# A change to a kernel

A Trainium2 kernel in Tile for eight cores. Each change is traced through the code before it is run; then its result is given, and at the end why.

## The inputs

From the reference program:

~~~python
kernel_name = 'mk_sandwich_d1_jaxref_r4_9863d5'
~~~

The reference program's inputs, by name, type and shape, before any split over the cores:

~~~text
L0_attn_hidden_states: bfloat16 [2, 2048, 1024]
L0_attn_w_qkv: bfloat16 [1536, 1024]
L0_attn_b_qkv: bfloat16 [1536]
L0_attn_w_dense: bfloat16 [1024, 1024]
L0_attn_b_dense: bfloat16 [1024]
L0_ffn_W_base: bfloat16 [1024, 1024]
L0_ffn_b_base: bfloat16 [1024]
L0_ffn_W_router: bfloat16 [8, 1024]
L0_ffn_A: bfloat16 [8, 16, 1024]
L0_ffn_B: bfloat16 [8, 1024, 16]
~~~

## The kernel

This version passes the check below. Parts that the changes do not touch are left out, as marked.

~~~python
import functools
import itertools
import numpy as np
import ml_dtypes
from concourse import mybir
import concourse.bass as bass
from concourse.masks import make_identity
ACT = mybir.ActivationFunctionType
ALU = mybir.AluOpType
F32 = mybir.dt.float32
BF = mybir.dt.bfloat16
ALL8 = ("core_a", "core_b", "hbm")
EPS = 1e-5
SM_SCALE = 1.0 / 32.0
PACE = 0.54
AHEAD = 8
WARM = 0.35
SAFE_LO, SAFE_HI = 1e-25, 1e25
def input_shard_spec():
    return {
        "L0_attn_hidden_states": ("core_a", None, None),
        "L0_attn_w_qkv": (None, ALL8),
        "L0_attn_w_dense": (None, ("core_a", "core_b")),
        "L0_ffn_W_base": (None, ALL8),
        "L0_ffn_W_router": (None, ALL8),
        "L0_ffn_A": (None, None, ALL8),
        "L0_ffn_B": (None, ALL8, None),
    }
def _rope_table():
    inv = (1.0 / 1000000.0 ** (np.arange(0, 32, 2, dtype=np.float32) / 32)).astype(np.float32)
    d = np.arange(128) % 32
    tab = np.zeros((4, 128, 2, 512), np.float32)
    for c in range(4):
        tok = ((4 * np.arange(8)[:, None] + c) * 64 + np.arange(64)[None, :]).reshape(-1).astype(np.float32)
        ang = (tok[None, :] * inv[d % 16][:, None]).astype(np.float32)
        tab[c, :, 0] = np.cos(ang)
        tab[c, :, 1] = np.where(d < 16, -1.0, 1.0)[:, None] * np.sin(ang)
    return tab.reshape(4, 128, 2, 4, 128).transpose(0, 1, 3, 2, 4).astype(ml_dtypes.bfloat16)
def _consts():
    t = np.zeros((128, 320), np.float32)
    for k in range(128):
        t[k, k] = 1.0
        t[k, 128 + (k ^ 16)] = 1.0
        t[k, 256 + k % 64 + 1 : 320] = -1e30
    return t.astype(ml_dtypes.bfloat16)
def _select():
    t = np.zeros((16, 8, 128), np.float32)
    for g in range(8):
        t[g, g] = 1.0
        t[8 + g, g] = 1.0
    return t.astype(ml_dtypes.bfloat16)
def kernel(tc, ins, outs):
# ... lines 53 to 59 left out
    G = [list(range(8))]
# ... lines 61 to 69 left out
    VG = nc.dram_tensor("vgather", [8, 9, 64, 264], BF)
    OB = [nc.dram_tensor("ogather%d" % t, [8, 128, 1024], BF) for t in range(2)]
    OA = [nc.dram_tensor("oagain%d" % t, [8, 128, 1024], BF) for t in range(4)]
    with (
        tc.tile_pool(name="const", bufs=1) as cst,
        tc.tile_pool(name="wts", bufs=1) as wts,
        tc.tile_pool(name="work", bufs=2) as wk,
        tc.tile_pool(name="pp", bufs=6) as ppool,
        tc.tile_pool(name="small", bufs=3) as sm,
        tc.tile_pool(name="psS", bufs=2, space=bass.MemoryType.PSUM) as psS,
        tc.tile_pool(name="psV", bufs=2, space=bass.MemoryType.PSUM) as psV,
        tc.tile_pool(name="psO", bufs=1, space=bass.MemoryType.PSUM) as psO,
    ):
        WKV = wts.tile([128, 8, 512], BF, name="WKV")
        WQ = wts.tile([128, 8, 1024], BF, name="WQ")
        WD = wts.tile([128, 8, 1024], BF, name="WD")
        WF = wts.tile([128, 8, 1288], BF, name="WF")
        KG = wts.tile([128, 72, 2, 64], BF, name="KG")
        KGv = KG[:].rearrange("p (r b) h k -> p r b (h k)", r=8)
        FL = wts.tile([128, 8, 16], BF, name="FL")
        shared = [WKV[:], WQ[:], WD[:], WF[:], KG[:], FL[:], VG[:]] + [o[:] for o in OB + OA]
        with tc.collective(replica_groups=G, shared_outs=shared, sems=22) as cc:
            sems = list(cc.sems)
            def bcast(dst, src, pattern, *acq):
                s = sems.pop(0)
                inc = cc.remote_dma_broadcast_einops(dst, src, remote_sem=s, repeat=pattern)
                cc.wait_inc(s, inc, acquire=list(acq))
            warm_in = cst.tile([1, 8], F32, name="warm_in")
            ctab = cst.tile([128, 320], BF, name="ctab")
            ident, perm, cmask = ctab[:, 0:128], ctab[:, 128:256], ctab[:, 256:320]
            w_nat = wts.tile([96, 16, 128], BF, tag="nat", name="w_nat")
# ... lines 101 to 106 left out
            xt = wts.tile([128, 4, 1024], BF, name="xt")
            xv = x_in[0].rearrange("(t jj c i) f -> c jj i t f", c=4, i=64, jj=2)
            def load_x(lo, hi):
                for jj in range(2):
                    nc.sync.dma_start(
                        out=xt[jj * 64 : jj * 64 + 64, lo:hi, :],
                        in_=xv[bass.ds(c_sp, 1), jj, :, lo:hi].rearrange("c i t f -> (c i) t f"),
                    )
            zero = cst.tile([64, 264], BF, name="zero")
# ... lines 116 to 119 left out
            brow = cst.tile([12, 128], BF, name="brow")
# ... lines 121 to 123 left out
            bv = cst.tile([1, 256], BF, name="bv")
# ... lines 125 to 128 left out
            ones1 = cst.tile([1, 128], BF, name="ones1")
            nc.gpsimd.memset(ones1[:], 1.0)
            onesb = cst.tile([128, 128], BF, name="onesb")
            nc.gpsimd.memset(onesb[:], 1.0)
            euler = cst.tile([128, 1], F32, name="euler")
            nc.gpsimd.memset(euler[:], float(np.e))
            mhalf = cst.tile([128, 1], F32, name="mhalf")
            nc.gpsimd.memset(mhalf[:], -0.5)
            iota8 = cst.tile([128, 8], F32, name="iota8")
# ... lines 138 to 140 left out
            def banks(*tags):
                turn = itertools.cycle(tags)
                def get(dt_, n):
                    tag = next(turn)
                    t_ = (psV if tag == "acc" else psO).tile([128, 512], F32, tag=tag, name="p_" + tag)
                    return t_[:].bitcast(dt_)[:, :n] if dt_ != F32 else t_[:, :n]
                get.skip = lambda: next(turn)
                return get
            bank_a, bank_b, bank_all = banks("oA"), banks("oB"), banks("oA", "oB", "acc", "acc")
            def stage(n):
                return wk.tile([128, 1288], BF, tag="stage", name="stage", bufs=3)[:, :n]
            order = tc.manual_schedule()
            order.__enter__()
            def warm(n, pool=psV, tag="acc"):
                ps = pool.tile([128, 512 if pool is psV else 1024], F32, tag=tag, name="warm")
                for _ in range(n):
                    nc.tensor.matmul(ps[:, 0:320], lhsT=ident, rhs=ctab[:], start=True, stop=True)
            ptw = [None, None]
            for e in (1, 0):
                ptw[e] = psS.tile([128, 1024], F32, tag="S", name="ptw")[:].bitcast(BF)[:, 0:1024]
# ... lines 161 to 175 left out
            rope = cst.tile([128, 4, 2, 128], BF, name="rope")
            def load_rope(lo, hi):
                nc.sync.dma_start(
                    out=rope[:, lo:hi], in_=rope_dram[bass.ds(c_sp, 1), :, lo:hi].rearrange("c p t s i -> (c p) t s i")
                )
            def behind(src_, *dsts):
                for dst in dsts:
                    nc.vector.tensor_scalar(out=dst, in0=src_, scalar1=0.0, scalar2=None, op0=ALU.mult)
# ... lines 184 to 186 left out
            biasT = cst.tile([128, 10], F32, name="biasT")
# ... lines 188 to 196 left out
            def rstd_of(mv):
                r = sm.tile([128, 1], F32, tag="rstd", name="rstd")
                ve = sm.tile([128, 1], F32, tag="ve", name="ve")
                nc.vector.tensor_scalar(out=ve[:], in0=mv[:, 1:2], scalar1=EPS, scalar2=None, op0=ALU.add)
                nc.gpsimd.tensor_tensor(out=r[:], in0=ve[:], in1=mhalf[:], op=ALU.pow)
                return r
            def stats():
                return sm.tile([128, 2, 6], F32, tag="st", name="st")
            def moments(st):
                mv = sm.tile([128, 2], F32, tag="mv", name="mv")
                nc.vector.bn_aggr(out=mv[:], in_=st[:].rearrange("p a b -> p (a b)"))
                return mv[:, 0:1], rstd_of(mv)
            def scaled(dst, src, mr):
                nc.vector.tensor_scalar(
                    out=dst, in0=src, scalar1=mr[0], scalar2=mr[1][:], op0=ALU.subtract, op1=ALU.mult
                )
            def half(n):
                return slice(n * 512, n * 512 + 512)
            def transposed(dst, src, pt, act=False):
                for n in range(2):
                    for k in range(4 * n, 4 * n + 4):
                        nc.tensor.transpose(pt[:, k * 128 : k * 128 + 128], src[:, k * 128 : k * 128 + 128], ident)
                    if act:
                        d = dst[:, 4 * n : 4 * n + 4].rearrange("p k c -> p (k c)")
                        if n == 0:
                            nc.scalar.copy(out=d, in_=pt[:, half(n)])
                        else:
                            nc.vector.tensor_copy(out=d, in_=pt[:, half(n)])
                if not act:
                    nc.vector.tensor_copy(out=dst.rearrange("p k c -> p (k c)"), in_=pt)
            class Rope:
                def __init__(self, dst3, ps, bias_cols, nblk, t, act):
                    self.dst3, self.ps, self.nblk, self.t = dst3, ps, nblk, t
                    self.qb = wk.tile([128, 512], BF, tag="qb", name="qb")[:, : 128 * nblk]
# ... lines 231 to 243 left out
                def blocks(self, a):
                    return a.rearrange("p (b t) -> p b t", b=self.nblk)
                def turn(self):
                    nblk = self.nblk
                    qs = wk.tile([128, 512], BF, tag="qs", name="qs", bufs=1)[:, : 128 * nblk]
                    nc.vector.stream_shuffle(out=qs, in_=self.qb, mask=[d ^ 16 for d in range(32)])
                    t1 = wk.tile([128, 512], BF, tag="t1", name="t1", bufs=1)[:, : 128 * nblk]
                    t2 = wk.tile([128, 512], BF, tag="t2", name="t2", bufs=1)[:, : 128 * nblk]
                    cos = rope[:, self.t, 0].unsqueeze(1).broadcast_to([128, nblk, 128])
                    sin = rope[:, self.t, 1].unsqueeze(1).broadcast_to([128, nblk, 128])
                    nc.vector.tensor_tensor(out=self.blocks(t1), in0=self.blocks(self.qb), in1=cos, op=ALU.mult)
                    nc.vector.tensor_tensor(out=self.blocks(t2), in0=self.blocks(qs), in1=sin, op=ALU.mult)
                    four = lambda a: a.rearrange("p (b j q) -> p b j q", b=nblk, j=2)
                    nc.vector.tensor_tensor(out=self.dst3, in0=four(t1), in1=four(t2), op=ALU.add)
# ... lines 258 to 269 left out
            KX = wts.tile([128, 2, 2, 64], BF, name="KX")
            VX56 = wts.tile([128, 264], BF, name="VX56")
            VX7 = wts.tile([128, 264], BF, name="VX7")
            def norm_stats(t):
                st = stats()
                for n in range(2):
                    nc.vector.bn_stats(out=st[:, n, :], in_=xt[:, t, half(n)])
                return moments(st)
            def norm_scale(t, mr):
                xn = wk.tile([128, 1024], BF, tag="xnx", name="xnx", bufs=1)
                scaled(xn[:], xt[:, t, :], mr)
                return xn
            def norm_turn(t, xn, ps, act=False):
                xT = wts.tile([128, 8, 128], BF, name="xnT%d" % t)
                transposed(xT[:], xn[:], ps(BF, 1024), act)
                xnT[t] = xT
            def piece(t, ps, act=False):
# ... lines 287 to 298 left out
                kown = wk.tile([128, 2, 2, 64], BF, tag="kown", name="kown")
# ... lines 300 to 317 left out
                vown = wk.tile([128, 8, 33], BF, tag="vown", name="vown")
# ... lines 319 to 331 left out
            def gather_k(t):
                kd = wts.tile([128, 2, 2, 4, 64], BF, name="Kd%d" % t)
                for r in range(4):
                    nc.vector.tensor_copy(out=kd[:, :, :, r, :], in_=KG[:, bass.ds(src_dv[r] + 2 * t, 2)])
                for i in range(2):
                    Kd[2 * t + i] = kd[:, i]
                if t < 2:
                    nc.vector.tensor_copy(
                        out=KX[:, :, t, :],
                        in_=KG[:, bass.ds((b4_dv + 3) * 9 + 2 + 2 * t, 1)].rearrange("p b h k -> p (b h) k"),
                    )
            def gather_v(t):
                vd = wts.tile([128, 2, 2, 264], BF, name="Vd%d" % t)
# ... lines 345 to 357 left out
            bd_b = cst.tile([128, 1024], BF, name="bd_b")
            bb_b = cst.tile([128, 1024], BF, name="bb_b")
            nat = {}
            def load_tail():
                both = wts.tile([128, 2, 1024], BF, tag="nat", name="both")
# ... lines 363 to 371 left out
                a_nat = nat["a_nat"] = wts.tile([128, 128], BF, name="a_nat")
                nc.sync.dma_start(out=a_nat[:], in_=A_in[:, :, :].rearrange("e r d -> (e r) d"))
                r_nat = nat["r_nat"] = wts.tile([8, 128], BF, name="r_nat")
                nc.sync.dma_start(out=r_nat[:], in_=W_router[:, :])
                bb_nat = nat["bb_nat"] = wts.tile([128, 8, 16], BF, name="bb_nat")
# ... lines 377 to 379 left out
            def tail_weights(ps):
# ... lines 381 to 383 left out
                for n in range(8):
                    nc.tensor.transpose(
                        pt[:, n * 128 : n * 128 + 128], wd_nat[:, n].rearrange("p k d -> p (k d)"), ident
                    )
                nc.vector.tensor_copy(out=md, in_=pt)
# ... lines 389 to 393 left out
                for n in range(8):
                    nc.tensor.transpose(pt[:, n * 128 : n * 128 + 128], wb_nat[:, n], ident)
                nc.vector.tensor_copy(out=mf[:, 0:1024], in_=pt)
                yield 0.5
                pt = ps(BF, 1024)
                nc.tensor.transpose(pt[:, 0:128], a_nat[:], ident)
                nc.tensor.transpose(pt[:, 128:136], r_nat[:], ident[0:8, 0:8])
                nc.tensor.transpose(pt[:, 136:264], bb_nat[:].rearrange("p e r -> p (e r)"), ident)
                nc.vector.tensor_copy(out=mf[:, 1024:1288], in_=pt[:, 0:264])
                yield 0.2
                bcast(WF[:], mf, "R p f -> S p R f", WF[:])
            QT = [wts.tile([128, 2, 2, 4, 64], BF, name="QT%d" % t) for t in range(4)]
            def project_half(t, h, ps, act=False):
                bank = ps(F32, 512)
                for blk in range(4):
                    c0 = (h * 4 + blk) * 128
                    for k in range(8):
                        nc.tensor.matmul(
                            bank[:, blk * 128 : blk * 128 + 128],
                            lhsT=WQ[:, k, c0 : c0 + 128],
                            rhs=xnT[t][:, k, :],
                            start=(k == 0),
                            stop=(k == 7),
                        )
                    yield 0.53
                turn = Rope(QT[t][:, :, h].rearrange("p j b q -> p b j q"), bank, biasT[:, 4 * h : 4 * h + 4], 4, t, act)
                turn.turn()
                turned.add((t, h))
            PX = [wts.tile([128, 1024], BF, name="PX%d" % u) for u in range(2)]
            REC = wts.tile([128, 16, 8], F32, name="REC")
            ctxT = {}
            def attention(slots, maxima=None):
                todo = []
                step = 0
                def flush(upto):
                    while todo and todo[0][0] <= upto:
                        todo.pop(0)[1]()
                for j in slots:
                    t, jj = j // 2, j % 2
                    if jj == 0:
                        ctxT[t] = wk.tile([128, 8, 128], BF, tag="ctxT", name="ctxT", bufs=4)
                    yield ("slot", j)
                    mrow = maxima(j) if maxima is not None else None
                    for u in range(2):
                        tiles = [(j, 0), (j, 1)] + [(i, a) for i in range(max(0, j - 3), j) for a in range(2)]
                        if j == 5 or j == 7:
                            tiles.append("x")
                        if j == 6:
                            tiles.append("x6")
                        grp = Group(j, u, len(tiles))
                        diag = None
                        for n, tl in enumerate(tiles):
                            if tl == "x6" and mrow is None:
                                part = (PX[u][64:128], VX56[64:128])
                            else:
                                part = scores(j, u, tl, mrow)
                                step += 1
                            last = n == len(tiles) - 1
                            if n == 0:
                                diag = part
                            else:
                                todo.append((step + 2, functools.partial(grp.weigh, *part)))
                            if last:
                                todo.append((step + 2, functools.partial(grp.weigh, *diag)))
                                todo.append((step + 2, grp.normalise))
                                todo.append((step + (4 if u and jj else 6), grp.transpose))
                            if mrow is not None or tl != "x6" and step % 2 == 0:
                                yield None
                                flush(step)
                                grp.pad()
                flush(step + 9)
            def scores(j, u, tl, mrow):
                t, jj = j // 2, j % 2
                q = QT[t]
                S = psS.tile([128, 1024], F32, tag="S", name="S")
                krows = slice(0, 128)
                if mrow is not None and tl == "x" and j == 5:
                    krows = slice(0, 64)
                elif tl == "x6":
                    krows = slice(64, 128)
                for h in range(2):
                    for bk in range(2):
                        r = 2 * u + bk
                        rows, low = slice(32 * r, 32 * r + 32), slice(32 * r, 32 * r + 16)
                        o = S[:, bk * 512 + h * 256 : bk * 512 + h * 256 + 256]
                        rhs = q[rows, jj, h].rearrange("p b q -> p (b q)")
                        if tl == "x" and j == 5 or tl == "x6":
                            mine = slice(64, 128) if tl == "x6" else slice(0, 64)
                            nc.tensor.matmul(o[mine], lhsT=KX[rows, h, 0, :], rhs=rhs, start=True, stop=True)
                            if mrow is None:
                                rhs6 = QT[3][rows, 0, h].rearrange("p b q -> p (b q)")
                                nc.tensor.matmul(o[64:128], lhsT=KX[rows, h, 0, :], rhs=rhs6, start=True, stop=True)
                        elif tl == "x":
                            nc.tensor.matmul(
                                o, lhsT=KX[rows, h].rearrange("p n k -> p (n k)"), rhs=rhs, start=True, stop=True
                            )
                        else:
                            i, a = tl
                            lk = Kd[i][rows, h, 2 * a : 2 * a + 2, :].rearrange("p r k -> p (r k)")
                            nc.tensor.matmul(o, lhsT=lk, rhs=rhs, start=True, stop=True)
                        if mrow is not None:
                            for p in range(2):
                                g = bk * 4 + h * 2 + p
                                nc.tensor.matmul(
                                    S[krows, g * 128 : g * 128 + 128],
# ... lines 499 to 504 left out
                if mrow is not None:
                    nc.vector.tensor_scalar(
                        out=S[krows, :], in0=S[krows, :], scalar1=2000.0, scalar2=None, op0=ALU.min
                    )
                if tl == "x" and j == 5 and mrow is None:
                    P = PX[u]
                elif tl == (j, 0):
                    P = ppool.tile([128, 1024], BF, tag="Pd", name="Pd", bufs=2)
                else:
                    P = ppool.tile([128, 1024], BF, tag="P", name="P")
                nc.scalar.activation(out=P[krows, :], in_=S[krows, :], func=ACT.Exp, scale=SM_SCALE)
                if tl == (j, 0):
                    nc.gpsimd.affine_select(
                        out=P[0:64, :],
                        in_=P[0:64, :],
                        pattern=[[0, 16], [1, 64]],
                        compare_op=ALU.is_ge,
                        fill=0.0,
                        base=0,
                        channel_multiplier=-1,
                    )
                if tl == "x" and j == 5:
                    return P[0:64], VX56[0:64]
                if tl == "x6":
# ... lines 529 to 532 left out
            class Group:
                def __init__(self, j, u, count):
                    self.j, self.u, self.count, self.n = j, u, count, 0
                    self.bank = None
                def allocate(self):
                    if self.bank is None:
                        self.bank = psV.tile([128, 512], F32, tag="acc", name="acc")
                        self.acc = self.bank[:, 0:264].rearrange("p (g d) -> p g d", g=8)
                def weigh(self, P, V):
                    self.allocate()
                    for h in range(2):
                        for bk in range(2):
                            kv = 4 * h + 2 * self.u + bk
                            for p in range(2):
                                c0 = bk * 512 + h * 256 + p * 128
                                nc.tensor.matmul(
                                    self.acc[:, h * 4 + bk * 2 + p, :],
                                    lhsT=P[:, c0 : c0 + 128],
                                    rhs=V[:, kv * 33 : kv * 33 + 33],
                                    start=(self.n == 0 and h == 0 and bk == 0 and p == 0),
                                    stop=(self.n == self.count - 1),
                                    skip_group_check=True,
                                )
                    self.n += 1
                    weighed[0] += 1
                def pad(self):
                    n = int((2 * WARM + 0.2 * (2 - weighed[0]) - spent[0]) / 0.0625)
                    spent[0], weighed[0] = 0.0, 0
                    if SEL[0] is not None:
                        return
                    self.allocate()
                    for _ in range(n):
                        nc.tensor.matmul(
                            self.bank[:, 392:512], lhsT=ident, rhs=ctab[:, 0:120], start=False, stop=True, skip_group_check=True
                        )
                def normalise(self):
                    rec = REC[:, 2 * self.j + self.u, :].unsqueeze(2)
                    nc.vector.reciprocal(out=rec, in_=self.acc[:, :, 32:33])
                    self.cn = wk.tile([128, 8, 32], BF, tag="cn", name="cn")
                    nc.vector.tensor_tensor(
                        out=self.cn[:], in0=self.acc[:, :, 0:32], in1=rec.broadcast_to([128, 8, 32]), op=ALU.mult
                    )
                def transpose(self):
                    t, jj = self.j // 2, self.j % 2
                    pt = self.bank[:, 264:392].bitcast(BF)
                    cf = self.cn[:].rearrange("p g d -> p (g d)")
                    for h in range(2):
                        nc.tensor.transpose(pt[:, h * 128 : h * 128 + 128], cf[:, h * 128 : h * 128 + 128], ident)
                    dst = ctxT[t][:].rearrange("p (h u e) t -> p u h e t", h=2, u=2)[:, self.u]
                    nc.vector.tensor_copy(
                        out=dst[:, :, :, jj * 64 : jj * 64 + 64], in_=pt.rearrange("p (h e q) -> p h e q", h=2, e=2)
                    )
                    done.add((self.j, self.u))
            done, SEL, spent, weighed = set(), [None], [0.0], [0]
            def row_maxima(j):
                t, jj = j // 2, j % 2
                out_ = []
                for u in range(2):
                    mneg = sm.tile([128, 8], F32, tag="mneg", name="mneg")
                    for bk in range(2):
                        rows = slice(32 * (2 * u + bk), 32 * (2 * u + bk) + 32)
                        one = slice(rows.start, rows.start + 1)
                        for h in range(2):
                            for p in range(2):
                                g = bk * 4 + h * 2 + p
                                lq = QT[t][rows, jj, h, 2 * p : 2 * p + 2, :].rearrange("p e q -> p (e q)")
                                S = psS.tile([128, 1024], F32, tag="S", name="S")
                                win = list(range(max(0, j - 3), j + 1))
                                for n, i in enumerate(win):
                                    o = S[:, n * 256 : n * 256 + 256]
                                    rk = Kd[i][rows, h, :, :].rearrange("p r k -> p (r k)")
                                    nc.tensor.matmul(o, lhsT=lq, rhs=rk, start=True, stop=False)
                                    nc.tensor.matmul(o, lhsT=onesb[one], rhs=VM[i][one], start=False, stop=True)
                                    if i == j:
                                        nc.tensor.matmul(
                                            o[:, 0:64], lhsT=ident, rhs=cmask, start=False, stop=True, skip_group_check=True
                                        )
                                m2 = sm.tile([128, 2], F32, tag="m2", name="m2")
                                nc.vector.tensor_reduce(
                                    out=m2[:, 0:1], in_=S[:, 0 : 256 * len(win)], axis=mybir.AxisListType.X, op=ALU.max
                                )
                                if j >= 5:
                                    n0, vm = {5: (1, VMX[:, 0:64]), 6: (1, VMX[:, 64:128]), 7: (2, VMX[:, 128:256])}[j]
                                    o = bank_a(F32, 64 * n0)
                                    rk = KX[rows, h, 0:n0, :].rearrange("p n k -> p (n k)")
                                    nc.tensor.matmul(o, lhsT=lq, rhs=rk, start=True, stop=False)
                                    nc.tensor.matmul(o, lhsT=onesb[one], rhs=vm[one], start=False, stop=True)
                                    nc.vector.tensor_reduce(out=m2[:, 1:2], in_=o, axis=mybir.AxisListType.X, op=ALU.max)
                                    nc.vector.tensor_tensor(out=m2[:, 0:1], in0=m2[:, 0:1], in1=m2[:, 1:2], op=ALU.max)
                                nc.vector.tensor_scalar(
                                    out=mneg[:, g : g + 1], in0=m2[:, 0:1], scalar1=-1.0, scalar2=None, op0=ALU.mult
                                )
                    mhl = sm.tile([128, 4, 2, 16], BF, tag="mhl", name="mhl", bufs=1)
                    nc.vector.memset(mhl[:], 0.0)
                    neg4 = mneg[:].unsqueeze(1).broadcast_to([128, 4, 8])
                    nc.vector.tensor_copy(out=mhl[:, :, 0, 0:8], in_=neg4)
                    nc.vector.tensor_tensor(out=mhl[:, :, 0, 8:16], in0=neg4, in1=mhl[:, :, 0, 0:8], op=ALU.subtract)
                    pt = bank_b(BF, 128)
                    nc.tensor.transpose(pt, mhl[:].rearrange("p r e g -> p (r e g)"), ident)
                    mT = sm.tile([128, 128], BF, tag="mT", name="mT", bufs=2)
                    nc.vector.tensor_copy(out=mT[:], in_=pt)
                    out_.append(mT)
                return out_
            def route(hp):
                lg = sm.tile([128, 136], F32, tag="lg", name="lg", bufs=2)
                nc.vector.tensor_copy(out=lg[:], in_=hp)
                mx = sm.tile([128, 8], F32, tag="mx", name="mx")
                ix = sm.tile([128, 8], mybir.dt.uint32, tag="ix", name="ix")
                nc.vector.max_with_indices(mx[:], ix[:], lg[:, 128:136])
                df = sm.tile([128, 1], F32, tag="df", name="df")
                nc.vector.tensor_tensor(out=df[:], in0=mx[:, 1:2], in1=mx[:, 0:1], op=ALU.subtract)
                ee = sm.tile([128, 1], F32, tag="ee", name="ee")
                nc.gpsimd.tensor_tensor(out=ee[:], in0=euler[:], in1=df[:], op=ALU.pow)
                ixf = sm.tile([128, 2], F32, tag="ixf", name="ixf")
                nc.vector.tensor_copy(out=ixf[:], in_=ix[:, 0:2])
                yield ("gap", 2)
                ep = sm.tile([128, 1], F32, tag="ep", name="ep")
                nc.vector.tensor_scalar(out=ep[:], in0=ee[:], scalar1=1.0, scalar2=0.5, op0=ALU.add, op1=ALU.mult)
                ww = sm.tile([128, 2], F32, tag="ww", name="ww")
                nc.vector.reciprocal(out=ww[:, 0:1], in_=ep[:])
                nc.vector.tensor_tensor(out=ww[:, 1:2], in0=ww[:, 0:1], in1=ee[:], op=ALU.mult)
                g1 = sm.tile([128, 8], F32, tag="g1", name="g1")
                g2 = sm.tile([128, 8], F32, tag="g2", name="g2")
# ... lines 656 to 661 left out
                hw = sm.tile([128, 128], BF, tag="hw", name="hw", bufs=2)
# ... lines 663 to 669 left out
            def post(t, fin, ps_):
                y = wk.tile([128, 1024], BF, tag="y", name="y")
# ... lines 672 to 682 left out
                yn = wk.tile([128, 1024], BF, tag="yn", name="yn")
                scaled(yn[:], y[:], mr)
                x1 = wk.tile([128, 1024], BF, tag="x1", name="x1")
# ... lines 686 to 692 left out
                xn = wk.tile([128, 1024], BF, tag="xn", name="xn")
                scaled(xn[:], x1[:], mr)
                yield ("gap", 1)
                xT = wk.tile([128, 8, 128], BF, tag="x1T", name="x1T")
# ... lines 697 to 705 left out
                y2 = wk.tile([128, 1024], BF, tag="y", name="y")
                st = stats()
                for n in range(2):
# ... lines 709 to 715 left out
                    if n == 0:
                        pt = ps_(BF, 128)
                        nc.tensor.transpose(pt, hw[:], ident)
                        hwT = sm.tile([128, 128], BF, tag="hwT", name="hwT", bufs=2)
# ... lines 720 to 729 left out
                yn = wk.tile([128, 1024], BF, tag="yn", name="yn")
                scaled(yn[:], y2[:], mr)
                fin.append(wk.tile([128, 1024], BF, tag="fin", name="fin", bufs=1))
                nc.vector.tensor_tensor(out=fin[0][:], in0=yn[:], in1=x1[:], op=ALU.add)
            early_dense = []
            def dense_part(u):
                for n in range(2):
                    for k in range(8):
                        if k // 2 % 2 == u:
                            nc.tensor.matmul(
                                early_dense[n], lhsT=ctxT[3][:, k, :], rhs=WD[:, k, half(n)], start=(k == 0), stop=False
                            )
                        if k % 4 == 3 - 2 * (1 - u):
                            yield 0.53
                    if u == 1:
                        nc.tensor.matmul(early_dense[n], lhsT=ones1[:], rhs=bd_b[0:1, half(n)], start=False, stop=True)
            def start_dense(ps):
                while any(th.parts for th in threads[:-1]) or not {(6, 0), (6, 1), (7, 0)} <= done:
                    yield ("gap", 1)
                early_dense.extend(ps(F32, 512) for n in range(2))
                yield from dense_part(0)
            def post_last(t, fin):
                ps_all = banks("acc", "acc")
                def shift_of(mr):
                    b = sm.tile([128, 1], F32, tag="shift", name="shift")
                    nc.vector.tensor_scalar(
                        out=b[:], in0=mr[0], scalar1=mr[1][:], scalar2=-1.0, op0=ALU.mult, op1=ALU.mult
                    )
                    return b
                st = stats()
                if not early_dense:
                    S = psS.tile([128, 1024], F32, tag="S", name="S")
                    early_dense.extend(S[:, half(n)] for n in range(2))
                    run(dense_part(0))
                D = early_dense
# ... lines 765 to 770 left out
                z = wk.tile([128, 1024], BF, tag="y", name="y")
# ... lines 772 to 781 left out
                xn = wk.tile([128, 1024], BF, tag="xn", name="xn")
                for n in range(2):
                    scaled(xn[:, half(n)], z[:, half(n)], mr)
                xT = wk.tile([128, 8, 128], BF, tag="x1T", name="x1T")
# ... lines 786 to 789 left out
                S = psS.tile([128, 1024], F32, tag="S", name="S")
# ... lines 791 to 795 left out
                x1 = wk.tile([128, 1024], BF, tag="x1", name="x1")
# ... lines 797 to 799 left out
                hwT = sm.tile([128, 128], BF, tag="hwT", name="hwT", bufs=2)
# ... lines 801 to 809 left out
                yn = wk.tile([128, 1024], BF, tag="yn", name="yn")
                f = wk.tile([128, 1024], BF, tag="xnx", name="xnx", bufs=1)
# ... lines 812 to 820 left out
            def store(t, src):
                for b in range(2):
                    ov = out[b].rearrange("(j c i) f -> j c i f", c=4, i=64)
                    for jj in range(2):
                        nc.sync.dma_start(
                            out=ov[2 * t + jj], in_=src[4 * b : 4 * b + 4, jj * 64 : jj * 64 + 64, :]
                        )
            O2 = KG[:].rearrange("p n h k -> p (n h k)")[:, 0:8192].rearrange("p (r f) -> p r f", r=8)
            def store_sbuf(t, src, cols, queues):
                for b in range(2):
                    ov = out[b].rearrange("(j c i) f -> j c i f", c=4, i=64)
                    for jj in range(2):
                        queues[jj].dma_start(
                            out=ov[2 * t + jj, :, :, cols].rearrange("c i f -> i c f"),
                            in_=src[jj * 64 : jj * 64 + 64, 4 * b : 4 * b + 4, cols],
                        )
            def finish(t, ps):
                while "weights" not in sent or not {(2 * t + jj, u) for jj in range(2) for u in range(2)} <= done:
                    yield ("gap", 1)
                fin = []
                yield from post(t, fin, ps)
                if t == 2:
                    bcast(O2, fin[0][:], "R p f -> S p R f", O2, WQ[:])
                    store_sbuf(t, O2, slice(0, 1024), (nc.sync, nc.sync))
                else:
                    dst = OB[t][:, :, :]
                    bcast(dst, fin[0][:], "R p f -> S R p f", dst, *((KG[:],) if t == 1 else ()))
                    store(t, OB[t])
            def finish_last(t):
                fin = []
                yield from post_last(t, fin)
                for n in range(2):
                    bcast(WQ[:, :, half(n)], fin[0][:, half(n)], "R p f -> S p R f", WQ[:, :, half(n)])
                for n in range(2):
                    store_sbuf(t, WQ, half(n), (nc.scalar, nc.sync))
            def drain(g):
                for _ in g:
                    pass
            class Thread:
                def __init__(self, *parts):
                    self.parts, self.sleep, self.hold = list(parts), 0, False
# ... lines 862 to 877 left out
            def gathers():
                for t in (1, 2, 3):
                    while t not in sent:
                        yield ("gap", 1)
                    gather_v(t)
                    yield ("gap", 6 if t == 1 else 8)
                    gather_k(t)
                    yield ("gap", 0)
            def run(g):
                while True:
                    try:
                        next(g)
                    except StopIteration as stop:
                        return stop.value
            def turned_norm(t, xn, ps):
                norm_turn(t, xn, ps)
                yield 0.5
# ... lines 895 to 907 left out
            def more_projections(ps):
                while 3 not in xnT:
                    yield ("gap", 1)
                for part in (
                    project_half(2, 0, ps),
                    project_half(2, 1, ps),
                    piece(3, ps),
                    project_half(3, 0, ps),
                    project_half(3, 1, ps),
                ):
                    yield from part
                    yield ("gap", 0)
            def next_part(g):
                for got in g:
                    if isinstance(got, tuple):
                        return
                    yield got
# ... lines 925 to 951 left out
            def advance_all(credit, steps=1):
                for th in threads:
                    th.sleep -= steps
                moved = True
                while moved and credit > 0.25:
                    moved = False
                    for th in threads:
                        if holder[0] not in (None, th) and th is not threads[0] or th.sleep > 0 or not th.parts:
                            continue
                        cost = th.advance()
                        if th is not threads[0]:
                            holder[0] = th if th.hold else None
                        moved = True
                        if cost is not None:
                            credit -= cost
                            spent[0] += cost
                        break
                return credit
            credit, holder = 0.0, [None]
            for got in attention(range(8)):
                if got is not None:
                    need = 3 if got[1] == 5 else got[1] // 2
                    while got[1] not in Kd or not {(need, 0), (need, 1)} <= turned:
                        advance_all(0.6)
                    continue
                alone = not any(th.parts for n, th in enumerate(threads[1:-1]) if n != 1)
                credit = advance_all(min(credit, 0.1) + (3 if alone else 2) * PACE, 2)
            def check_range():
                rr = sm.tile([128, 2], F32, tag="rr", name="rr")
                recf = REC[:].rearrange("p n g -> p (n g)")
                nc.vector.tensor_reduce(out=rr[:, 0:1], in_=recf, axis=mybir.AxisListType.X, op=ALU.min)
                nc.vector.tensor_reduce(out=rr[:, 1:2], in_=recf, axis=mybir.AxisListType.X, op=ALU.max)
                bad = sm.tile([128, 2], BF, tag="bad", name="bad")
                nc.vector.tensor_scalar(
                    out=bad[:, 0:1], in0=rr[:, 0:1], scalar1=SAFE_LO, scalar2=0.0, op0=ALU.is_ge, op1=ALU.is_equal
                )
                nc.vector.tensor_scalar(
                    out=bad[:, 1:2], in0=rr[:, 1:2], scalar1=SAFE_HI, scalar2=0.0, op0=ALU.is_le, op1=ALU.is_equal
                )
                fps = banks("acc")(F32, 2)
                nc.tensor.matmul(fps, lhsT=onesb[:], rhs=bad[:], start=True, stop=True)
                fl = sm.tile([128, 16], BF, tag="fl", name="fl")
                nc.gpsimd.memset(fl[:], 0.0)
                nc.vector.tensor_copy(out=fl[:, 0:2], in_=fps)
                bcast(FL[:], fl[:], "R p f -> S p R f", FL[:])
            def read_flag():
                fsum = sm.tile([128, 1], F32, tag="fsum", name="fsum")
                nc.vector.tensor_reduce(
                    out=fsum[:], in_=FL[:].rearrange("p r f -> p (r f)"), axis=mybir.AxisListType.X, op=ALU.add
                )
                flag = sm.tile([128, 1], mybir.dt.int32, tag="flag", name="flag")
                nc.vector.tensor_copy(out=flag[:], in_=fsum[:])
                return flag
# ... lines 1005 to 1008 left out
            next(last)
            count = 0
            for th in threads[:-1]:
                while th.parts:
                    th.advance()
                    count += 1
                    if count == AHEAD:
                        next(last)
            if count < AHEAD:
                next(last)
            run(last)
# ... lines 1020 to 1023 left out
            with tc.If(unsafe > 0):
# ... lines 1025 to 1028 left out
                VM = [(VMa, VMb)[i // 4][:, (i % 4) * 256 : (i % 4) * 256 + 256] for i in range(8)]
                VMX = VMb[:, 1024:1280]
                def keys_on_all(dst, col):
                    nc.tensor.matmul(dst, lhsT=col.broadcast_to([128, 128]), rhs=ident, start=True, stop=True)
                for i in range(8):
# ... lines 1034 to 1057 left out
~~~

## The check

Each version is built for the chip and then run in the instruction-level simulator with its race detector on. The run must end, and the outputs must be finite and agree with the reference within bounds. A version can fail by a data race, a semaphore race, a deadlock, NaN or inf, wrong values, a read of memory that it has not written, or a refusal by the build. The simulator fills memory that was never written with NaN and refuses most reads of bytes that still belong to an earlier tile. Tile gives a tile its slot at its first write; tiles of one tag take their slots in the order in which the code first writes them, while other ready work may be reordered; a deadlock over slots is found when the kernel is built. The race detector takes semaphore waits and drains, with what follows from them, as order. Queue order serves between TensorE's matmuls and transposes, except in the row-tile case below; on another engine it does not order a compute instruction's write after an earlier compute instruction's read, whatever the distance. It also counts as data races, when nothing orders them, two engines on one PSUM bank and 32-partition quadrant, reads included; two matmuls from different row tiles of one tiling mode into one bank and quadrant; and two Pool instructions in which different Q7 cores both read or both write the same 16 partitions, the cores being counted from each operand's start partition. A wait on an engine's compute instruction covers its earlier compute instructions. Most reads of SBUF or PSUM bytes last written under another tensor's name are refused, padding included.

## Change 1, to the kernel above

~~~diff
--- before.py
+++ after.py
@@ -420,7 +420,10 @@
                 turn.turn()
                 turned.add((t, h))
             PX = [wts.tile([128, 1024], BF, name="PX%d" % u) for u in range(2)]
-            REC = wts.tile([128, 16, 8], F32, name="REC")
+            GOOD = wts.tile([128, 256], BF, name="GOOD")
+            nc.gpsimd.memset(GOOD[:], 1.0)
+            zeros = cst.tile([128, 128], BF, name="zeros")
+            nc.gpsimd.memset(zeros[:], 0.0)
             ctxT = {}
             def attention(slots, maxima=None):
                 todo = []
@@ -456,7 +459,6 @@
                             if last:
                                 todo.append((step + 2, functools.partial(grp.weigh, *diag)))
                                 todo.append((step + 2, grp.normalise))
-                                todo.append((step + (4 if u and jj else 6), grp.transpose))
                             if mrow is not None or tl != "x6" and step % 2 == 0:
                                 yield None
                                 flush(step)
@@ -537,22 +539,22 @@
                 def allocate(self):
                     if self.bank is None:
                         self.bank = psV.tile([128, 512], F32, tag="acc", name="acc")
-                        self.acc = self.bank[:, 0:264].rearrange("p (g d) -> p g d", g=8)
                 def weigh(self, P, V):
                     self.allocate()
-                    for h in range(2):
-                        for bk in range(2):
+                    ones_col = V[:, 32:33].broadcast_to([V.shape[0], 32])
+                    for part, h in ((0, 0), (0, 1), (1, 0), (1, 1)):
+                        for ct in range(4):
+                            bk, p = ct // 2, ct % 2
                             kv = 4 * h + 2 * self.u + bk
-                            for p in range(2):
-                                c0 = bk * 512 + h * 256 + p * 128
-                                nc.tensor.matmul(
-                                    self.acc[:, h * 4 + bk * 2 + p, :],
-                                    lhsT=P[:, c0 : c0 + 128],
-                                    rhs=V[:, kv * 33 : kv * 33 + 33],
-                                    start=(self.n == 0 and h == 0 and bk == 0 and p == 0),
-                                    stop=(self.n == self.count - 1),
-                                    skip_group_check=True,
-                                )
+                            c0 = bk * 512 + h * 256 + p * 128
+                            nc.tensor.matmul(
+                                self.bank[32 * ct : 32 * ct + 32, part * 256 + h * 128 : part * 256 + h * 128 + 128],
+                                lhsT=ones_col if part else V[:, kv * 33 : kv * 33 + 32],
+                                rhs=P[:, c0 : c0 + 128],
+                                start=(self.n == 0 and part == 0 and h == 0),
+                                stop=(self.n == self.count - 1),
+                                skip_group_check=True,
+                            )
                     self.n += 1
                     weighed[0] += 1
                 def pad(self):
@@ -563,25 +565,25 @@
                     self.allocate()
                     for _ in range(n):
                         nc.tensor.matmul(
-                            self.bank[:, 392:512], lhsT=ident, rhs=ctab[:, 0:120], start=False, stop=True, skip_group_check=True
+                            self.bank[:, 0:120], lhsT=zeros[:], rhs=ctab[:, 0:120], start=(self.n == 0), stop=True, skip_group_check=True
                         )
                 def normalise(self):
-                    rec = REC[:, 2 * self.j + self.u, :].unsqueeze(2)
-                    nc.vector.reciprocal(out=rec, in_=self.acc[:, :, 32:33])
-                    self.cn = wk.tile([128, 8, 32], BF, tag="cn", name="cn")
-                    nc.vector.tensor_tensor(
-                        out=self.cn[:], in0=self.acc[:, :, 0:32], in1=rec.broadcast_to([128, 8, 32]), op=ALU.mult
-                    )
-                def transpose(self):
                     t, jj = self.j // 2, self.j % 2
-                    pt = self.bank[:, 264:392].bitcast(BF)
-                    cf = self.cn[:].rearrange("p g d -> p (g d)")
+                    rec = wk.tile([128, 256], F32, tag="rec", name="rec")
+                    nc.vector.reciprocal(out=rec[:], in_=self.bank[:, 256:512])
+                    dst = ctxT[t][:].rearrange("p (h u e) t -> p u h e t", h=2, u=2)[:, self.u]
                     for h in range(2):
-                        nc.tensor.transpose(pt[:, h * 128 : h * 128 + 128], cf[:, h * 128 : h * 128 + 128], ident)
-                    dst = ctxT[t][:].rearrange("p (h u e) t -> p u h e t", h=2, u=2)[:, self.u]
-                    nc.vector.tensor_copy(
-                        out=dst[:, :, :, jj * 64 : jj * 64 + 64], in_=pt.rearrange("p (h e q) -> p h e q", h=2, e=2)
-                    )
+                        cols = slice(h * 128, h * 128 + 128)
+                        nc.vector.tensor_tensor(
+                            out=dst[:, h, :, jj * 64 : jj * 64 + 64],
+                            in0=self.bank[:, cols].rearrange("p (e q) -> p e q", e=2),
+                            in1=rec[:, cols].rearrange("p (e q) -> p e q", e=2),
+                            op=ALU.mult,
+                        )
+                    for bound, op in ((SAFE_LO, ALU.is_ge), (SAFE_HI, ALU.is_le)):
+                        nc.vector.scalar_tensor_tensor(
+                            out=GOOD[:], in0=rec[:], scalar=bound, in1=GOOD[:], op0=op, op1=ALU.mult
+                        )
                     done.add((self.j, self.u))
             done, SEL, spent, weighed = set(), [None], [0.0], [0]
             def row_maxima(j):
@@ -977,22 +979,15 @@
                 alone = not any(th.parts for n, th in enumerate(threads[1:-1]) if n != 1)
                 credit = advance_all(min(credit, 0.1) + (3 if alone else 2) * PACE, 2)
             def check_range():
-                rr = sm.tile([128, 2], F32, tag="rr", name="rr")
-                recf = REC[:].rearrange("p n g -> p (n g)")
-                nc.vector.tensor_reduce(out=rr[:, 0:1], in_=recf, axis=mybir.AxisListType.X, op=ALU.min)
-                nc.vector.tensor_reduce(out=rr[:, 1:2], in_=recf, axis=mybir.AxisListType.X, op=ALU.max)
-                bad = sm.tile([128, 2], BF, tag="bad", name="bad")
-                nc.vector.tensor_scalar(
-                    out=bad[:, 0:1], in0=rr[:, 0:1], scalar1=SAFE_LO, scalar2=0.0, op0=ALU.is_ge, op1=ALU.is_equal
-                )
-                nc.vector.tensor_scalar(
-                    out=bad[:, 1:2], in0=rr[:, 1:2], scalar1=SAFE_HI, scalar2=0.0, op0=ALU.is_le, op1=ALU.is_equal
-                )
-                fps = banks("acc")(F32, 2)
+                rr = sm.tile([128, 1], F32, tag="rr", name="rr")
+                nc.vector.tensor_reduce(out=rr[:], in_=GOOD[:], axis=mybir.AxisListType.X, op=ALU.min)
+                bad = sm.tile([128, 1], BF, tag="bad", name="bad")
+                nc.vector.tensor_scalar(out=bad[:], in0=rr[:], scalar1=0.0, scalar2=None, op0=ALU.is_equal)
+                fps = banks("acc")(F32, 1)
                 nc.tensor.matmul(fps, lhsT=onesb[:], rhs=bad[:], start=True, stop=True)
                 fl = sm.tile([128, 16], BF, tag="fl", name="fl")
                 nc.gpsimd.memset(fl[:], 0.0)
-                nc.vector.tensor_copy(out=fl[:, 0:2], in_=fps)
+                nc.vector.tensor_copy(out=fl[:, 0:1], in_=fps)
                 bcast(FL[:], fl[:], "R p f -> S p R f", FL[:])
             def read_flag():
                 fsum = sm.tile([128, 1], F32, tag="fsum", name="fsum")
~~~

### Trace

1. The hunks, in order.
 - `REC` (512 B per partition) goes. `GOOD` [128,256] BF in `wts` and `zeros` [128,128] BF in `cst` come, both memset on Pool.
 - The `grp.transpose` entry leaves `todo`.
 - `weigh` swaps operands: V is stationary with 32 columns, P is moving. Output is `self.bank[32*ct:32*ct+32, part*256+h*128 : +128]`, with a second part from `ones_col`.
 - `pad` writes columns 0:120 of the bank with `zeros` as stationary operand, `start=(self.n == 0)`.
 - `normalise` reads the bank, writes tag `rec` (F32, 2 slots), then `ctxT` and `GOOD`. Tag `cn` goes.
 - `check_range` reduces `GOOD`; `bad`, `fps` and the used column of `fl` shrink to one column.

2. Shapes in `weigh`. For a full tile V is 128 rows, lhsT [128,32], rhs [128,128], out 32 partitions by 128 columns. For j=5, part `P[0:64], VX56[0:64]`, and for j=6, `PX[u][64:128], VX56[64:128]`, K is 64 and both operands start at the same partition. Outputs start at 0, 32, 64 and 96, which are column-tile starts. The last column is 256+128+128 = 512, exactly one bank of F32. `broadcast_to` as a stationary operand is also formed by `keys_on_all`. Legal.

3. Does `start` clear a live sum? First `weigh` (n=0): part 0, h=0, ct=0..3 each have start True. The Trainium skill's PSUM page gives the zero region as the whole bank times the written quadrants. ct=1 clears only quadrant 1, so ct=0 keeps its bits. Then (0,1), (1,0), (1,1) find clear bits at columns 128:512 and overwrite, setting them. At n=1 all bits are set and everything adds. In the last trip, the `diag` part, nothing clears. Each quadrant has one start and it comes first in it, so the sums hold.

4. Does `pad` disturb them? With n=0 it starts, clears, and writes zeros at 0:120; the first `weigh` clears again. With n>0, start False adds 0·ctab at 0:120. Columns 0:120 of `ctab` are identity values, finite, and the -1e30 lies from column 256. Could a pad come after `normalise`? The last entries are queued at `step + 2`, while `grp.pad()` acts on the current group; by the flush that reaches them the loop has built a new `Group`. j=0,u=0: steps 1 and 2, normalise at 4, and at step 4 the current group is u=1. Harmless.

5. Row and column tiles on TensorE. Within one bank the stationary widths are 32 (`weigh`) and 128 (`pad`). Distinct ct's write distinct quadrants. K=64 at rows 0:64 occurs only in j=5 groups and at 64:128 only in j=6 groups, different bank tiles, with a DVE read and slot release between any reuse. K=128 parts use one full row tile. So two row tiles of one tiling mode do not meet in a bank and quadrant here.

6. Layout into `ctxT`. The old transpose turned columns `g*32+d`, g = h*4+bk*2+p, into partitions 32*(bk*2+p)+d for each h, with queries (e q) along the row. The new partition is 32*ct+d with ct = 2*bk+p, query column c0+0..127. `dst[:, h, :, jj*64:...]` is [128,2,64] and so are both inputs. The same values land in the same places.

7. Denominator. `V[:, 32:33]` is head 0's count column, used for all eight heads. Are the eight count columns equal? The lines filling `vown` and the zero rows are left out; the layout `[128, 8, 33]` and the key-wise meaning of the column give no reason for a head to differ. Broadcast to 32 columns, every partition of quadrant ct gets the sum for its own (h, bk, p), because rhs is the same `P[:, c0:c0+128]`. All 256 columns on all 128 partitions are written, so `reciprocal` reads no unset word.

8. DVE operands. `tensor_tensor` takes one PSUM input and one SBUF input, within the one-PSUM-input rule. `scalar_tensor_tensor` has two SBUF inputs, both starting at partition 0, so the quadrant hang does not arise. Output over `in1` is the identical range, elementwise. (rec >= SAFE_LO)*GOOD, then (rec <= SAFE_HI)*GOOD: an out-of-range value or a NaN gives 0. `GOOD` is set to 1.0 before the first read, with Tile tracking Pool to DVE.

9. `check_range`: min over 256 columns, 1 where the min is 0, ones-matmul gives a count up to 128, exact in BF. `fl` is zeroed in full by Pool, then column 0 is written. `FL[:]` is summed as before. Nothing unset is broadcast.

10. `psV` slots and scheduling. Removing `transpose` frees a bank at `step+2` instead of up to `step+6`; no new holder of tag `acc` appears. `done` is set sooner, so `finish` and `start_dense` may begin earlier. `start_dense` still needs (6,0), (6,1), (7,0) and all other threads empty; by then `ctxT[3]`'s u=0 half is written in code order. How its remainder is drained is partly left out. No slot cycle shows.

11. Space, from printed tiles, 32-byte rounding. Before:
 - `wts`: WKV, WQ, WD, WF, KG 80000; FL, nat, xt, KX, VX56, VX7 13632+512 = 14144; xnT 8192; Kd 8192; Vd 8448; a_nat, r_nat, bb_nat 768; QT 8192; PX 4096; REC 512. Total 132544.
 - `cst` 8800. `pp` 16384.
 - `work`: stage 7776, qb/qs/t1/t2 5120, xnx 2048, kown 1024, vown 1088, ctxT 8192, cn 1024, y/yn/x1/xn/x1T 20480, fin 2048: 48800.
 - `small` about 4992.
 
 Sum 211520 of about 208 KiB. Growth: GOOD replaces REC evenly, zeros +256, rec 2048 against cn 1024: +1280. New sum 212800, only just under. Tight; tiles on left-out lines, such as VMa and VMb, would be counted in the old fit too and cannot be settled here.

12. Weighing. No certain fault follows. The riskiest new access is the bank shared by four column tiles and `pad`; `start=(self.n == 0 and part == 0 and h == 0)` with one clear per quadrant closes it. The possible failure left is a build refusal for space, by a margin of under 200 B. A pass is expected.

Verdict before the run: it passes the check (chance of passing: 72 in 100).

### Result

The version passed the check.

## Why change 1 passed

A near version read memory that it had not written, or went out of bounds:

~~~text
concourse.bass_interp.WorkerFailure: Worker process crashed during simulation: 1 (exit code 1), 2 (exit code 1), 3 (exit code 1), 4 (exit code 1), 5 (exit code 1), 6 (exit code 1), 7 (exit code 1), 8 (exit code 1)
Worker 1 raised RuntimeError: Attempt to read data for psum tensor acc_2677 (id: 114) accessed memory that's potentially conflicting with
- acc_2247 (line 541, id: 92)
(The other workers' errors are in this exception's `raised`, and on stderr.)
~~~

From that version to this one:

~~~diff
--- before.py
+++ after.py
@@ -566,5 +566,5 @@
                     for _ in range(n):
                         nc.tensor.matmul(
-                            self.bank[:, 0:120], lhsT=zeros[:], rhs=ctab[:, 0:120], start=False, stop=True, skip_group_check=True
+                            self.bank[:, 0:120], lhsT=zeros[:], rhs=ctab[:, 0:120], start=(self.n == 0), stop=True, skip_group_check=True
                         )
                 def normalise(self):
~~~

The easiest place to break was `pad` running before its group's first `weigh`. In group (0, 0) the first yield comes at step 2, but the earliest `weigh` is queued for step 4. There `pad` calls `self.allocate()` with `self.n == 0`, so any matmul it issues is the first access to a reused bank. Later groups repeat this order; the failing one is a later group, since the earlier tile in the message also comes from `allocate`.

The rule is the Trainium skill's: a matmul without `first_mm` adds where `has_written` is set. The checker counts that add as a read. The last `weigh` calls of an earlier group leave the bits set on all 512 columns, and the `transpose` that used to follow them is removed.

With `start=False` the near version read `acc_2677` where the bytes were still those of `acc_2247`, a tile that the message places at `allocate`'s line. The message names no instruction, but the only line that differs is the `start` of `pad`, and with it the read is gone: `pad` made the read. Here `start=(self.n == 0)` clears the bits on all four quadrants and overwrites.

The passing kernel had `start=False` too. Its protection was likely the closing BF16 transpose, which by the skill clears the bank's bits, so a later pad overwrote.

After a pad, each quadrant gets its own start in `weigh`, first in that quadrant, so no sum loses its bits. On a chip (not run) the near pad would add zero to finite stale sums, and `weigh` would then clear and overwrite.

The trace in hindsight. The cause was only half reached. Step 4 has the right line, "With n=0 it starts, clears, and writes zeros", but asks only whether sums are disturbed, not whose bytes a pad without start would add to. Step 3 soundly closes the four starts.

Step 12 is false where `start=(self.n == 0 and part == 0 and h == 0)` "closes it": that line runs after the early pad; the pad's own `start=(self.n == 0)` closes it.

Step 4's "-1e30 lies from column 256" is off by one: the slice begins at 256 + 0 + 1 = 257.

Step 11 recounts to 212800 bytes of about 208 KiB. The pass settles that the build found room, and step 7's guess about equal count columns, which rested on left-out lines, for the tested inputs.

To carry over. When a change removes the last bit-clearing TensorE write to a reused PSUM bank, check that the first matmul into the next tile of that tag, filler matmuls included, carries `start`.
